# Double-buffered xBC projection weights, with the xBC projections, their evacuations, the first conv taps and the rms broadcast issued earlier

A Trainium2 kernel in raw Bass, reviewed for correctness before it was run.

## The reference

~~~python
import numpy as np
import jax
import jax.numpy as jnp
def _softmax(x, axis=-1):
    return jax.nn.softmax(x, axis=axis)
def _gelu(x):
    return jax.nn.gelu(x, approximate=True)
def _silu(x):
    return jax.nn.silu(x)
def _sigmoid(x):
    return jax.nn.sigmoid(x)
def _layernorm(x, axis=-1, eps=1e-5):
    m = jnp.mean(x, axis=axis, keepdims=True)
    v = jnp.var(x, axis=axis, keepdims=True)
    return (x - m) / jnp.sqrt(v + eps)
def _scatter_add(tgt, idx, src, axis=0):
    return tgt.at[idx].add(src)
def _segment_sum(src, seg, n):
    return jax.ops.segment_sum(src, seg, n)
kernel_name = 'mk_conv_seq_d1_conv_nchw128_0a5bc7'
def setup_inputs(seed: int = 0):
    np.random.seed(seed)
    _w = jnp.asarray
    def _rec_inputs():
        import jax
        import jax.numpy as jnp
        _gk = jax.random.key(seed)
        x = -0.0002928 + 1 * jax.random.normal(jax.random.fold_in(_gk, 1), (8, 128, 64, 64), jnp.float32)
        return x
    x = _rec_inputs()
    def _L0_conv_setup():
        import jax, jax.numpy as jnp
        import numpy as np
        from jax import lax
        B, C, H, W = (8, 128, 64, 64)
        DS, HD = (64, 32)
        DIN = 2 * C
        NH = DIN // HD
        DCONV = 4
        CONVCH = DIN + 2 * DS
        NBR = 5
        GN_GROUPS = 8
        TEMP = 10000.0
        def _perms():
            idx = np.arange(H * W).reshape(H, W)
            row = idx.reshape(-1)
            col = idx.T.reshape(-1)
            sh = idx.copy()
            sh[1::2] = sh[1::2, ::-1]
            sv = idx.T.copy()
            sv[1::2] = sv[1::2, ::-1]
            perms = [row, col, sh.reshape(-1), sv.reshape(-1)]
            return ([jnp.asarray(p) for p in perms], [jnp.asarray(np.argsort(p)) for p in perms])
        PERMS, INVS = _perms()
        def _pos_emb():
            half = C // 2
            dim_t = TEMP ** (np.arange(0, half, 2, dtype=np.float32) / half)
            ph = np.arange(H, dtype=np.float32)[:, None] / dim_t
            pw = np.arange(W, dtype=np.float32)[:, None] / dim_t
            eh = np.stack([np.sin(ph), np.cos(ph)], 2).reshape(H, -1)[:, :half]
            ew = np.stack([np.sin(pw), np.cos(pw)], 2).reshape(W, -1)[:, :C - half]
            emb = np.concatenate([np.broadcast_to(eh[:, None, :], (H, W, half)), np.broadcast_to(ew[None, :, :], (H, W, C - half))], -1)
            return jnp.asarray(emb.transpose(2, 0, 1))
        POS = _pos_emb()
        def _mamba(u, Wi, cw, Alog, dtb, Dp, nw, Wo):
            b, L, _ = u.shape
            zxbcdt = u @ Wi
            z = zxbcdt[..., :DIN]
            xBC = zxbcdt[..., DIN:DIN + CONVCH]
            dt = zxbcdt[..., DIN + CONVCH:]
            xBC = lax.conv_general_dilated(xBC, cw[:, None, :], (1,), [(DCONV - 1, 0)], dimension_numbers=('NWC', 'WIO', 'NWC'), feature_group_count=CONVCH)
            xBC = jax.nn.silu(xBC)
            xh = xBC[..., :DIN].reshape(b, L, NH, HD)
            Bm = xBC[..., DIN:DIN + DS]
            Cm = xBC[..., DIN + DS:]
            dt = jax.nn.softplus(dt + dtb)
            dA = jnp.exp(dt * -jnp.exp(Alog))
            def step(h, inp):
                dA_t, dt_t, x_t, B_t, C_t = inp
                h = dA_t[:, :, None, None] * h + (dt_t[:, :, None] * x_t)[..., None] * B_t[:, None, None, :]
                y = jnp.einsum('bhdn,bn->bhd', h, C_t)
                return (h, y)
            xs = (dA.transpose(1, 0, 2), dt.transpose(1, 0, 2), xh.transpose(1, 0, 2, 3), Bm.transpose(1, 0, 2), Cm.transpose(1, 0, 2))
            h0 = jnp.zeros((b, NH, HD, DS), u.dtype)
            _, ys = lax.scan(step, h0, xs)
            y = ys.transpose(1, 0, 2, 3) + Dp[None, None, :, None] * xh
            y = y.reshape(b, L, DIN) * jax.nn.silu(z)
            y = y * lax.rsqrt(jnp.mean(y * y, -1, keepdims=True) + 1e-05) * nw
            return y @ Wo
        def _forward(x, pos_proj_w, local_w, W_in, conv_w, A_log, dt_bias, Dp, norm_w, W_out, se_w1, se_b1, se_w2, se_b2, proj_w, gn_gamma, gn_beta):
            xp = x + jnp.einsum('chw,oc->ohw', POS.astype(x.dtype), pos_proj_w)[None]
            local = jax.nn.gelu(lax.conv_general_dilated(xp, local_w, (1, 1), 'SAME', dimension_numbers=('NCHW', 'OIHW', 'NCHW'), feature_group_count=C))
            seq = xp.reshape(B, C, H * W).transpose(0, 2, 1)
            branches = [local]
            for i in range(4):
                u = jnp.take(seq, PERMS[i], axis=1)
                y = _mamba(u, W_in[i], conv_w[i], A_log[i], dt_bias[i], Dp[i], norm_w[i], W_out[i])
                y = jnp.take(y, INVS[i], axis=1)
                branches.append(y.transpose(0, 2, 1).reshape(B, C, H, W))
            stacked = jnp.stack(branches, 1)
            desc = stacked.mean(axis=(2, 3, 4))
            wts = jax.nn.sigmoid(jax.nn.gelu(desc @ se_w1 + se_b1) @ se_w2 + se_b2)
            fused = (stacked * wts[:, :, None, None, None]).sum(1)
            concat = stacked.reshape(B, NBR * C, H, W)
            proj = jnp.einsum('bihw,oi->bohw', concat, proj_w)
            g = proj.reshape(B, GN_GROUPS, -1)
            g = (g - g.mean(-1, keepdims=True)) * lax.rsqrt(g.var(-1, keepdims=True) + 1e-05)
            proj = jax.nn.gelu(g.reshape(B, C, H, W) * gn_gamma[None, :, None, None] + gn_beta[None, :, None, None])
            return x + fused + proj
        key = jax.random.key(seed)
        ks = jax.random.split(key, 20)
        n = lambda k, s, sc: jax.random.normal(k, s, jnp.float32) * sc
        return {'x': n(ks[0], (B, C, H, W), 1.0), 'pos_proj_w': n(ks[1], (C, C), C ** (-0.5)), 'local_w': n(ks[2], (C, 1, 3, 3), 0.2), 'W_in': n(ks[3], (4, C, DIN + CONVCH + NH), C ** (-0.5)), 'conv_w': n(ks[4], (4, DCONV, CONVCH), 0.3), 'A_log': n(ks[5], (4, NH), 0.5), 'dt_bias': n(ks[6], (4, NH), 0.5), 'Dp': n(ks[7], (4, NH), 1.0), 'norm_w': jnp.ones((4, DIN), jnp.float32) + n(ks[8], (4, DIN), 0.02), 'W_out': n(ks[9], (4, DIN, C), DIN ** (-0.5)), 'se_w1': n(ks[10], (NBR, 2), 0.5), 'se_b1': n(ks[11], (2,), 0.1), 'se_w2': n(ks[12], (2, NBR), 0.5), 'se_b2': n(ks[13], (NBR,), 0.1), 'proj_w': n(ks[14], (C, NBR * C), (NBR * C) ** (-0.5)), 'gn_gamma': jnp.ones((C,), jnp.float32), 'gn_beta': jnp.zeros((C,), jnp.float32)}
    _L0_conv_all = _L0_conv_setup()
    _L0_conv_in = {k: v for k, v in _L0_conv_all.items() if k in ('pos_proj_w', 'local_w', 'W_in', 'conv_w', 'A_log', 'dt_bias', 'Dp', 'norm_w', 'W_out', 'se_w1', 'se_b1', 'se_w2', 'se_b2', 'proj_w', 'gn_gamma', 'gn_beta', )}
    del _L0_conv_all
    return {
        "x": x,
        "L0_conv_pos_proj_w": _L0_conv_in["pos_proj_w"],
        "L0_conv_local_w": _L0_conv_in["local_w"],
        "L0_conv_W_in": _L0_conv_in["W_in"],
        "L0_conv_conv_w": _L0_conv_in["conv_w"],
        "L0_conv_A_log": _L0_conv_in["A_log"],
        "L0_conv_dt_bias": _L0_conv_in["dt_bias"],
        "L0_conv_Dp": _L0_conv_in["Dp"],
        "L0_conv_norm_w": _L0_conv_in["norm_w"],
        "L0_conv_W_out": _L0_conv_in["W_out"],
        "L0_conv_se_w1": _L0_conv_in["se_w1"],
        "L0_conv_se_b1": _L0_conv_in["se_b1"],
        "L0_conv_se_w2": _L0_conv_in["se_w2"],
        "L0_conv_se_b2": _L0_conv_in["se_b2"],
        "L0_conv_proj_w": _L0_conv_in["proj_w"],
        "L0_conv_gn_gamma": _L0_conv_in["gn_gamma"],
        "L0_conv_gn_beta": _L0_conv_in["gn_beta"],
    }
def reference(x, L0_conv_pos_proj_w, L0_conv_local_w, L0_conv_W_in, L0_conv_conv_w, L0_conv_A_log, L0_conv_dt_bias, L0_conv_Dp, L0_conv_norm_w, L0_conv_W_out, L0_conv_se_w1, L0_conv_se_b1, L0_conv_se_w2, L0_conv_se_b2, L0_conv_proj_w, L0_conv_gn_gamma, L0_conv_gn_beta):
    import jax
    import jax.numpy as jnp
    def _L0_conv_ref(x, pos_proj_w, local_w, W_in, conv_w, A_log, dt_bias, Dp, norm_w, W_out, se_w1, se_b1, se_w2, se_b2, proj_w, gn_gamma, gn_beta):
        import jax, jax.numpy as jnp
        import numpy as np
        from jax import lax
        B, C, H, W = (8, 128, 64, 64)
        DS, HD = (64, 32)
        DIN = 2 * C
        NH = DIN // HD
        DCONV = 4
        CONVCH = DIN + 2 * DS
        NBR = 5
        GN_GROUPS = 8
        TEMP = 10000.0
        def _perms():
            idx = np.arange(H * W).reshape(H, W)
            row = idx.reshape(-1)
            col = idx.T.reshape(-1)
            sh = idx.copy()
            sh[1::2] = sh[1::2, ::-1]
            sv = idx.T.copy()
            sv[1::2] = sv[1::2, ::-1]
            perms = [row, col, sh.reshape(-1), sv.reshape(-1)]
            return ([jnp.asarray(p) for p in perms], [jnp.asarray(np.argsort(p)) for p in perms])
        PERMS, INVS = _perms()
        def _pos_emb():
            half = C // 2
            dim_t = TEMP ** (np.arange(0, half, 2, dtype=np.float32) / half)
            ph = np.arange(H, dtype=np.float32)[:, None] / dim_t
            pw = np.arange(W, dtype=np.float32)[:, None] / dim_t
            eh = np.stack([np.sin(ph), np.cos(ph)], 2).reshape(H, -1)[:, :half]
            ew = np.stack([np.sin(pw), np.cos(pw)], 2).reshape(W, -1)[:, :C - half]
            emb = np.concatenate([np.broadcast_to(eh[:, None, :], (H, W, half)), np.broadcast_to(ew[None, :, :], (H, W, C - half))], -1)
            return jnp.asarray(emb.transpose(2, 0, 1))
        POS = _pos_emb()
        def _mamba(u, Wi, cw, Alog, dtb, Dp, nw, Wo):
            b, L, _ = u.shape
            zxbcdt = u @ Wi
            z = zxbcdt[..., :DIN]
            xBC = zxbcdt[..., DIN:DIN + CONVCH]
            dt = zxbcdt[..., DIN + CONVCH:]
            xBC = lax.conv_general_dilated(xBC, cw[:, None, :], (1,), [(DCONV - 1, 0)], dimension_numbers=('NWC', 'WIO', 'NWC'), feature_group_count=CONVCH)
            xBC = jax.nn.silu(xBC)
            xh = xBC[..., :DIN].reshape(b, L, NH, HD)
            Bm = xBC[..., DIN:DIN + DS]
            Cm = xBC[..., DIN + DS:]
            dt = jax.nn.softplus(dt + dtb)
            dA = jnp.exp(dt * -jnp.exp(Alog))
            def step(h, inp):
                dA_t, dt_t, x_t, B_t, C_t = inp
                h = dA_t[:, :, None, None] * h + (dt_t[:, :, None] * x_t)[..., None] * B_t[:, None, None, :]
                y = jnp.einsum('bhdn,bn->bhd', h, C_t)
                return (h, y)
            xs = (dA.transpose(1, 0, 2), dt.transpose(1, 0, 2), xh.transpose(1, 0, 2, 3), Bm.transpose(1, 0, 2), Cm.transpose(1, 0, 2))
            h0 = jnp.zeros((b, NH, HD, DS), u.dtype)
            _, ys = lax.scan(step, h0, xs)
            y = ys.transpose(1, 0, 2, 3) + Dp[None, None, :, None] * xh
            y = y.reshape(b, L, DIN) * jax.nn.silu(z)
            y = y * lax.rsqrt(jnp.mean(y * y, -1, keepdims=True) + 1e-05) * nw
            return y @ Wo
        def _forward(x, pos_proj_w, local_w, W_in, conv_w, A_log, dt_bias, Dp, norm_w, W_out, se_w1, se_b1, se_w2, se_b2, proj_w, gn_gamma, gn_beta):
            xp = x + jnp.einsum('chw,oc->ohw', POS.astype(x.dtype), pos_proj_w)[None]
            local = jax.nn.gelu(lax.conv_general_dilated(xp, local_w, (1, 1), 'SAME', dimension_numbers=('NCHW', 'OIHW', 'NCHW'), feature_group_count=C))
            seq = xp.reshape(B, C, H * W).transpose(0, 2, 1)
            branches = [local]
            for i in range(4):
                u = jnp.take(seq, PERMS[i], axis=1)
                y = _mamba(u, W_in[i], conv_w[i], A_log[i], dt_bias[i], Dp[i], norm_w[i], W_out[i])
                y = jnp.take(y, INVS[i], axis=1)
                branches.append(y.transpose(0, 2, 1).reshape(B, C, H, W))
            stacked = jnp.stack(branches, 1)
            desc = stacked.mean(axis=(2, 3, 4))
            wts = jax.nn.sigmoid(jax.nn.gelu(desc @ se_w1 + se_b1) @ se_w2 + se_b2)
            fused = (stacked * wts[:, :, None, None, None]).sum(1)
            concat = stacked.reshape(B, NBR * C, H, W)
            proj = jnp.einsum('bihw,oi->bohw', concat, proj_w)
            g = proj.reshape(B, GN_GROUPS, -1)
            g = (g - g.mean(-1, keepdims=True)) * lax.rsqrt(g.var(-1, keepdims=True) + 1e-05)
            proj = jax.nn.gelu(g.reshape(B, C, H, W) * gn_gamma[None, :, None, None] + gn_beta[None, :, None, None])
            return x + fused + proj
        return _forward(x, pos_proj_w, local_w, W_in, conv_w, A_log, dt_bias, Dp, norm_w, W_out, se_w1, se_b1, se_w2, se_b2, proj_w, gn_gamma, gn_beta)
    def _gn(v, G=32, eps=1e-5):
        B_, C_, H_, W_ = v.shape
        g = v.reshape(B_, G, C_ // G, H_, W_)
        m = jnp.mean(g, axis=(2, 3, 4), keepdims=True)
        s = jnp.var(g, axis=(2, 3, 4), keepdims=True)
        return ((g - m) / jnp.sqrt(s + eps)).reshape(v.shape)
    def _ln_c(v, eps=1e-6):
        m = jnp.mean(v, axis=1, keepdims=True)
        s = jnp.var(v, axis=1, keepdims=True)
        return (v - m) / jnp.sqrt(s + eps)
    def _ln_t(v, eps=1e-5):
        m = jnp.mean(v, axis=-1, keepdims=True)
        s = jnp.var(v, axis=-1, keepdims=True)
        return (v - m) / jnp.sqrt(s + eps)
    def _to_tokens(v):
        B_, C_, H_, W_ = v.shape
        return v.reshape(B_, C_, H_ * W_).transpose(0, 2, 1)
    def _from_tokens(t, like):
        B_, C_, H_, W_ = like.shape
        return t.transpose(0, 2, 1).reshape(B_, C_, H_, W_)
    x = _L0_conv_ref(x, L0_conv_pos_proj_w, L0_conv_local_w, L0_conv_W_in, L0_conv_conv_w, L0_conv_A_log, L0_conv_dt_bias, L0_conv_Dp, L0_conv_norm_w, L0_conv_W_out, L0_conv_se_w1, L0_conv_se_b1, L0_conv_se_w2, L0_conv_se_b2, L0_conv_proj_w, L0_conv_gn_gamma, L0_conv_gn_beta)
    return x
_drawn_inputs = setup_inputs
def setup_inputs(seed=0):
    import zlib
    import numpy as np
    out = dict(_drawn_inputs(seed))
    spreads = {'L0_conv_gn_gamma': (1.0, 0.2), 'L0_conv_gn_beta': (0.0, 0.1)}
    factors = {'L0_conv_norm_w': 4.268,
     'L0_conv_se_w1': 8.0,
     'L0_conv_se_b1': 8.0,
     'L0_conv_se_w2': 8.0,
     'L0_conv_se_b2': 3.279}
    for name, (base, spread) in spreads.items():
        noise = np.random.default_rng([zlib.crc32(name.encode()), seed]).standard_normal(out[name].shape)
        drawn = base * np.exp(spread * noise) if base else spread * noise
        out[name] = jnp.asarray(drawn.astype(out[name].dtype))
    for name, factor in factors.items():
        out[name] = (out[name] * factor).astype(out[name].dtype)
    return out
~~~

## The kernel before

This version passed the check below.

Parts that the change does not touch are left out, as marked.

~~~python
from contextlib import ExitStack
import numpy as np
import concourse.bass as bass
from concourse import mybir
F32 = mybir.dt.float32
BF16 = mybir.dt.bfloat16
ALU = mybir.AluOpType
ACT = mybir.ActivationFunctionType
AX_X = mybir.AxisListType.X
BATCH, CH, HEIGHT, WIDTH = 8, 128, 64, 64
PIX = HEIGHT * WIDTH
DIRS = 4
STATE = 64
HEADS, HEAD = 8, 32
INNER = HEADS * HEAD
CONV = INNER + 2 * STATE
XBLK = CONV // 128
TAPS = 4
CHUNK = 128
TILE = 512
CPT = TILE // CHUNK
TPD = PIX // TILE
TILES = DIRS * TPD
NCHUNK = PIX // CHUNK
BRANCHES = 5
GROUP = CH // 8
REP = 4
SPLIT = 3
EPS = 1e-5
C_IDENT, C_TRI, C_LAST, C_GROUP, C_POS = 0, 128, 256, 384, 512
C_SEL, C_NEG, C_FLAG, C_GE1, C_GE2, C_GE0 = 576, 608, 640, 680, 681, 682
C_COLS = 683
V_ALOG, V_DTB, V_DP, V_W1, V_B1, V_W2, V_B2 = 0, 32, 64, 96, 106, 108, 118
V_COLS = 123
def shape_constants():
# ... lines 36 to 40 left out
    t[:, C_GROUP:C_GROUP + 128] = (i[:, None] // GROUP == i[None, :] // GROUP) / GROUP
    half = CH // 2
    freq = 10000.0 ** (np.arange(0, half, 2, dtype=np.float32) / half)
    ph = np.arange(HEIGHT, dtype=np.float32)[:, None] / freq
    emb = np.stack([np.sin(ph), np.cos(ph)], 2).reshape(HEIGHT, -1).T
# ... lines 46 to 58 left out
def build(nc, a, out):
    ctx = ExitStack()
    with ctx:
        def sb(name, shape, dt=F32):
            return ctx.enter_context(nc.sbuf_tensor(name, shape, dt))
        def sem(name):
            return ctx.enter_context(nc.semaphore(name))
        useq = sb("useq", [128, DIRS * PIX])
        local = sb("local", [128, PIX])
        arena1 = sb("arena1", [128, PIX])
        arena2 = sb("arena2", [128, 3 * (3 + TILE) + 6 * TILE])
        csp = sb("csp", [128, PIX], BF16)
        sel = sb("sel", [128, DIRS * HEADS], BF16)
        ident_b = sb("ident_b", [128, 128], BF16)
        later = sb("later", [128, 128], BF16)
        neg = sb("neg", [128, DIRS * HEADS], BF16)
        const = sb("const", [128, C_COLS])
        vbc = sb("vbc", [128, V_COLS])
        ones = sb("ones", [128, 128])
        dt_tok = sb("dt_tok", [128, DIRS * NCHUNK * HEADS])
        wdt_tok = sb("wdt_tok", [128, DIRS * NCHUNK * HEADS])
        dec_bc = sb("dec_bc", [128, DIRS * NCHUNK * 4])
        wz = sb("wz", [128, INNER])
        sel_e = sb("sel_e", [128, DIRS * INNER], BF16)
        wo_all = sb("wo_all", [128, DIRS * 2 * CH])
        wdt = sb("wdt", [128, DIRS * 32])
        wx = sb("wx", [128, CONV])
        wo = sb("wo", [128, 2 * CH])
        taps = sb("taps", [128, DIRS * XBLK * TAPS])
        lw = sb("lw", [128, 9])
        pw_t = sb("pw_t", [128, BRANCHES * CH])
        posw_t = sb("posw_t", [128, CH])
        pos = sb("pos", [128, 2 * 64])
        gnp = sb("gnp", [128, 2])
        nw_t = sb("nw_t", [128, 8])
        d_col = sb("d_col", [128, DIRS * 2])
        dirpar = sb("dirpar", [128, 2])
        sums = sb("sums", [128, BRANCHES * TPD])
        small = sb("small", [128, 64])
        xs = sb("xs", [128, 2 * CPT * CONV])
        c_low = sb("c_low", [64, 2 * CPT * CHUNK])
        xbg = sb("xbg", [128, 2 * 448])
        xdt = sb("xdt", [128, 2 * INNER])
        xw = sb("xw", [128, 2 * INNER])
        xd = sb("xd", [128, 2 * INNER])
        thz = sb("thz", [128, TILE])
        gate = sb("gate", [128, 2 * TILE])
        ecs = sb("ecs", [128, 2 * TILE])
        y1 = sb("y1", [128, INNER])
        y2 = sb("y2", [128, 2 * INNER])
        ygs = [sb(f"yg{n}", [128, 2 * TILE]) for n in range(2)]
        sq = sb("sq", [128, 2 * TILE])
        var = sb("var", [128, CPT])
        rms = sb("rms", [128, CPT])
        half_pow = sb("half_pow", [128, CPT])
        rbc = sb("rbc", [128, TILE])
        st = sb("st", [128, 2 * CHUNK])
        st_dec = sb("st_dec", [128, CHUNK])
        ps = ctx.enter_context(nc.psum_tensor("ps", [128, 8 * 512], F32))
        def bank(n, lo=0, hi=512):
            return ps[:, 512 * n + lo:512 * n + hi]
        B_PX, B_T, B_D, B_Y, B_PZ, B_S = 0, 1, 2, 4, 6, 7
# ... lines 121 to 123 left out
        RAW = 3 + TILE
        raw = arena2[:, 0:3 * RAW].rearrange("p (j t) -> p j t", j=XBLK)
        conv = arena2[:, 3 * RAW:3 * RAW + 3 * TILE].rearrange("p (j t) -> p j t", j=XBLK)
        tanh = arena2[:, 3 * RAW + 3 * TILE:3 * RAW + 6 * TILE].rearrange("p (j t) -> p j t", j=XBLK)
        y_banks = ps[:, 512 * B_Y:512 * B_Y + 1024].rearrange("p (m t) -> p m t", m=2)
        seq = useq[:, :].rearrange("p (d n) -> p d n", d=DIRS)
        work1, work2 = arena1[:, :], arena2[:, 0:PIX]
        vrow = arena2[0:1, 128:128 + V_COLS]
        S = {n: sem(n) for n in (
            "phase", "loaded", "setup_step", "x_loaded", "prep_step", "local_step", "scan_step",
            "post_step", "proj_ready", "proj_evac", "fuse_step", "stored", "part_ready",
            "wx_loaded", "wz_loaded", "wo_loaded", "xbc_ready", "z_ready", "e_ready",
            "xbc_evac", "thz_ready", "gate_done", "ecs_ready", "first_tap", "tap_done", "conv_done", "tanh_done",
            "silu_done", "tbank_ready", "d_ready", "xbg_ready", "l_ready", "x_ready", "m_ready",
            "st_ready", "sdec_ready", "s_upd", "b_done", "y1_done", "ysum_done", "y3_done", "yg_ready",
            "sq_ready", "ss_ready", "ss_evac", "var_done", "r_ready", "rbc_mm", "rbc_ready", "out_ready",
            "o_evac", "stat_step", "wdt_step", "settled")}
        SETUP_BARS, BATCH_BARS = 7, 17
# ... lines 142 to 149 left out
        def alive(t):
            return not isinstance(t, int) or 0 <= t < TILES
        def first(t):
            return isinstance(t, int) and t == 0
        def lagged(t, c, lag):
            return (t, c - lag) if c >= lag else (t - 1, c - lag + CPT)
        def tile_no(b, t):
            return b * TILES + t
        def chunk_no(b, t, c):
            return (b * TILES + t) * CPT + c
        def earlier(eng, name, b, t, c, lag):
            if not (first(t) and c < lag):
                eng.wait_ge(S[name], chunk_no(b, t, c) - lag + 1)
        def heads(ap, n=HEAD):
            p, h = ap.shape
            return ap.unsqueeze(2).broadcast_to([p, h, n])
        def by_head(ap):
            return ap.rearrange("p (h d) -> p h d", h=HEADS)
        def table(tab, t, c, n=HEADS):
            ap = tab[:, bass.ds((t * CPT + c) * n, n)]
            return heads(ap)
        P_USES = {B_PX: (("xbc", 1, 0), ("xbc", 2, 0), ("xbc", 0, 1), ("out", 0, -2)),
                  B_PZ: (("z", 0, -1), ("e", 1, -1), ("z", 1, -1), ("e", 0, 0))}
        READ_OUT = {"xbc": ("xbc_evac", XBLK), "out": ("o_evac", 1),
                    "z": ("gate_done", 2), "e": ("ecs_ready", 2)}
        def p_wait(pe, b, i, kind, part=0):
            uses = [u for us in P_USES.values() if (kind, part) in [x[:2] for x in us] for u in us]
            at = [u[:2] for u in uses].index((kind, part))
            for back in range(1, 4 * len(uses)):
                k, body = (at - back) % len(uses), i + (at - back) // len(uses)
                name, part_, lag = uses[k]
                if alive(body + lag):
                    evac, per = READ_OUT[name]
                    pe.wait_ge(S[evac], per * tile_no(b, body + lag) + part_ + 1)
                    return
        RING = 2 * CPT
        def slot(odd, c, lag=0):
            return (CPT * odd + c - lag) % RING
        def xs_of(s):
            return xs[:, s * CONV:s * CONV + CONV].rearrange("p (j t) -> p j t", j=XBLK)
        def c_of(s):
            return c_low[:, s * CHUNK:s * CHUNK + CHUNK]
        def pair_of(ap, c):
            return ap[:, TILE * (c // 2):TILE * (c // 2) + TILE].rearrange("p (m t) -> p m t", m=2)[
                :, :, CHUNK * (c % 2):CHUNK * (c % 2) + CHUNK]
        def two(ap):
# ... lines 196 to 206 left out
        def sp_setup(sp):
            L = S["loaded"]
# ... lines 209 to 216 left out
            sp.dma_start(small[:, 0:32].rearrange("p (d n) -> p d n", d=DIRS),
                         w_in[:, :, INNER + CONV:INNER + CONV + HEADS]).then_inc(L, 16)
            sp.dma_start(wo_all[:, :].rearrange("p (d m o) -> p d m o", d=DIRS, m=2),
                         a["W_out"].rearrange("d (m k) o -> k d m o", m=2)).then_inc(L, 16)
            sp.dma_start(lw[:, :], a["local_w"].rearrange("c u i j -> c (u i j)")).then_inc(L, 16)
            sp.dma_start(gnp[:, 0:1], a["gn_gamma"].rearrange("(c o) -> c o", o=1)).then_inc(L, 16)
            sp.dma_start(gnp[:, 1:2], a["gn_beta"].rearrange("(c o) -> c o", o=1)).then_inc(L, 16)
            sp.dma_start(arena1[:, 0:640], a["proj_w"]).then_inc(L, 16)
            sp.dma_start(arena1[:, 640:768], a["pos_proj_w"]).then_inc(L, 16)
            sp.dma_start(arena1[0:8, 768:896], a["norm_w"].rearrange("d (m k) -> (d m) k", m=2)).then_inc(L, 16)
            sp.dma_start(arena1[0:16, 1024:1024 + CONV], a["conv_w"].rearrange("d k c -> (d k) c")).then_inc(L, 16)
            sp.wait_ge(L, 16 * 17)
            for n in range(SETUP_BARS):
                barrier(sp, n)
        def sp_body(sp, b, t, odd):
            i = t + 1
            if alive(t - 1):
                if not first(t - 1):
                    sp.wait_ge(S["out_ready"], tile_no(b, t - 1))
                    settle(sp)
                sp.dma_start(wo[:, :], wo_all[:, bass.ds((t - 1) // TPD * 2 * CH, 2 * CH)]).then_inc(S["wo_loaded"], 16)
            if alive(i + 1):
                if not first(i + 1):
                    sp.wait_ge(S["xbc_ready"], 3 * tile_no(b, i + 1))
                    settle(sp)
                load_w(sp, i + 1, wx, INNER, INNER + CONV, "wx_loaded")
            if alive(i):
                if not first(i):
                    sp.wait_ge(S["z_ready"], 2 * tile_no(b, i))
                    settle(sp)
                load_w(sp, i, wz, 0, INNER, "wz_loaded")
        def load_w(sp, i, dst, lo, hi, name):
            d = i // TPD
            w = a["W_in"][d, :, lo:hi] if isinstance(d, int) else \
                a["W_in"][bass.ds(d, 1), :, lo:hi].rearrange("d c n -> c (d n)")
            sp.dma_start(dst[:, :], w).then_inc(S[name], 16)
        def sp_program(sp):
            sp_setup(sp)
            with sp.Fori(0, BATCH) as b:
                x_img = a["x"][bass.ds(b, 1)].rearrange("b c h w -> c (b h w)")
                sp.dma_start(seq[:, 0, :], x_img).then_inc(S["x_loaded"], 16)
                sp.wait_ge(S["x_loaded"], 32 * b + 16)
                settle(sp)
                for n in range(15):
                    bar(sp, b, n)
                run_tiles(sp, b, sp_body)
                bar(sp, b, 15)
                sp.dma_start(work2, x_img).then_inc(S["x_loaded"], 16)
                sp.wait_ge(S["x_loaded"], 32 * b + 32)
                out_img = out[bass.ds(b, 1)].rearrange("b c h w -> c (b h w)")
                for q in range(4):
                    sp.wait_ge(S["part_ready"], 4 * b + q + 1)
                    sp.dma_start(out_img[:, q * 1024:(q + 1) * 1024], work2[:, q * 1024:(q + 1) * 1024])\
                        .then_inc(S["stored"], 16)
                sp.wait_ge(S["stored"], 64 * b + 64)
                settle(sp)
                bar(sp, b, 16)
        def pe_setup(pe):
            barrier(pe, 0)
            mm = nc.tensor
            for k in range(BRANCHES):
                mm.transpose(bank(k, 0, 128), arena1[:, 128 * k:128 * k + 128], ident)
            mm.transpose(bank(5, 0, 128), arena1[:, 640:768], ident)
            mm.transpose(bank(6, 0, 8), arena1[0:8, 768:896], ident[0:8, 0:8])
            for j in range(XBLK):
                mm.transpose(bank(6, 16 + 16 * j, 32 + 16 * j), arena1[0:16, 1024 + 128 * j:1152 + 128 * j],
                             ident[0:16, 0:16])
            mm.matmul(bank(7, 0, V_COLS), ones[0:1, :], vrow[0:1, :], start=True, stop=True)
            barrier(pe, 1)
            barrier(pe, 2)
            mm.matmul(bank(0, 0, 64), posw_t[0:64, :], const[0:64, C_POS:C_POS + 64], start=True, stop=True)
            mm.matmul(bank(1, 0, 64), posw_t[64:128, :], const[64:128, C_POS:C_POS + 64], start=True, stop=True)
            for n in range(3, SETUP_BARS):
                barrier(pe, n)
        def pe_prep(pe, b):
            mm = nc.tensor
            bar(pe, b, 0)
            bar(pe, b, 1)
            bar(pe, b, 2)
            for q in range(TPD):
                for d in range(DIRS):
                    mm.matmul(ps[32 * d:32 * d + 32, 512 * q:512 * q + 512], wdt[:, 32 * d:32 * d + 32],
                              seq[:, d, 512 * q:512 * q + 512], start=True, stop=True)
            bar(pe, b, 3)
            bar(pe, b, 4)
# ... lines 302 to 307 left out
                mm.transpose(ps[:, 128 * j:128 * j + 128], work1[:, 128 * j:128 * j + 128], ident)
            bar(pe, b, 8)
            bar(pe, b, 9)
            for q in range(2):
                mm.matmul(bank(q), const[:, C_LAST:C_LAST + 128], wdt_tok[:, 512 * q:512 * q + 512],
                          start=True, stop=True)
            for n in range(10, 15):
                bar(pe, b, n)
        def pe_body(pe, b, t, odd):
            mm = nc.tensor
            i = t + 1
            for c in range(CPT):
                if c == 3 and alive(t - 1):
                    pe.wait_ge(S["sq_ready"], CPT * tile_no(b, t))
                    pe.wait_ge(S["xbg_ready"], chunk_no(b, t, 3) if alive(t) else chunk_no(b, t, 0))
                    for j in range(CPT):
                        for m in range(2):
                            last = mm.matmul(bank(B_T, 448 + j, 449 + j),
                                             sq[:, TILE * m + CHUNK * j:TILE * m + CHUNK * j + CHUNK],
                                             ones[:, 0:1], start=(m == 0), stop=(m == 1))
                    last.then_inc(S["ss_ready"], 1)
                if alive(t):
                    chunk_head(pe, b, t, c, slot(odd, c))
                if c == 0 and alive(t - 2):
                    pe.wait_ge(S["r_ready"], tile_no(b, t - 2) + 1)
                    pe.wait_ge(S["s_upd"], chunk_no(b, t, 0) - 1 if alive(t - 1) else chunk_no(b, t - 1, 0))
                    for j in range(CPT):
                        last = mm.matmul(bank(B_S, CHUNK * j, CHUNK * j + CHUNK),
                                         rms[:, j:j + 1].broadcast_to([128, 128]), ident, start=True, stop=True)
                    last.then_inc(S["rbc_mm"], 1)
                tb, cb = lagged(t, c, 1)
                if alive(tb):
                    if c == 0 and alive(t - 2):
                        pe.wait_ge(S["rbc_ready"], tile_no(b, t - 2) + 1)
                    chunk_tail(pe, b, tb, cb, slot(odd, c, 1))
                if c == 0:
                    project_xbc(pe, b, i, 1)
                    project_z(pe, b, i, t, 0)
                if c == 1:
                    project_xbc(pe, b, i, 2)
                    spread_cs(pe, b, i, t, 1)
                if c == 2:
                    project_xbc(pe, b, i + 1, 0)
                    project_z(pe, b, i, t, 1)
                if c == 3:
                    if alive(t - 1):
                        pe.wait_ge(S["wo_loaded"], 16 * tile_no(b, t - 1) + 16)
                        p_wait(pe, b, i, "out")
                        for m in range(2):
                            last = mm.matmul(bank(B_PX), wo[:, 128 * m:128 * m + 128],
                                             ygs[1 - odd][:, TILE * m:TILE * m + TILE],
                                             start=(m == 0), stop=(m == 1))
                        last.then_inc(S["out_ready"], 1)
                    spread_cs(pe, b, i, i, 0)
        def project_xbc(pe, b, i, j):
            if not alive(i):
                return
            n = tile_no(b, i)
            if j == 0:
                pe.wait_ge(S["wx_loaded"], 16 * n + 16)
            p_wait(pe, b, i - 1 if j == 0 else i, "xbc", j)
            nc.tensor.matmul(bank(B_PX), wx[:, 128 * j:128 * j + 128], useq[:, bass.ds(i * TILE, TILE)],
                             start=True, stop=True).then_inc(S["xbc_ready"], 1)
        def project_z(pe, b, i, tile, pair):
            if not alive(tile):
                return
            n = tile_no(b, tile)
            if pair == 0:
                pe.wait_ge(S["wz_loaded"], 16 * n + 16)
            p_wait(pe, b, i, "z", pair)
            for m in range(2):
                last = nc.tensor.matmul(bank(B_PZ, 256 * m, 256 * m + 256), wz[:, 128 * m:128 * m + 128],
                                        useq[:, bass.ds(tile * TILE + 256 * pair, 256)], start=True, stop=True)
            last.then_inc(S["z_ready"], 1)
        def spread_cs(pe, b, i, tile, pair):
            if not alive(tile):
                return
            p_wait(pe, b, i, "e", pair)
            d = tile // TPD
            for m in range(2):
                last = nc.tensor.matmul(bank(B_PZ, 256 * m, 256 * m + 256),
                                        sel_e[:, bass.ds(d * INNER + 128 * m, 128)],
                                        csp[:, bass.ds(tile % TPD * TILE + 256 * pair, 256)],
                                        start=True, stop=True)
            last.then_inc(S["e_ready"], 1)
        def chunk_head(pe, b, t, c, at):
            mm = nc.tensor
            k = chunk_no(b, t, c)
            pe.wait_ge(S["silu_done"], k + 1)
# ... lines 397 to 400 left out
            mm.matmul(bank(B_T, 320, 448), xs_of(at)[0:64, 2, :], c_of(at),
                      start=True, stop=True).then_inc(S["tbank_ready"], 1)
            earlier(pe, "l_ready", b, t, c, 1)
            d = t // TPD
            cols = csp[:, bass.ds(t % TPD * TILE + c * CHUNK, CHUNK)]
            for q in range(2):
                for h in range(4):
                    mm.matmul(bank(B_D + q, 128 * h, 128 * h + 128),
                              sel[:, bass.ds(d * HEADS + 4 * q + h, 1)].broadcast_to([128, 128]), cols,
                              start=(h == 0), stop=False, skip_group_check=True)
                mm.matmul(bank(B_D + q), ident_b[:, :], later[:, :].unsqueeze(1).broadcast_to([128, 4, 128]),
                          start=False, stop=False, skip_group_check=True)
                last = mm.matmul(bank(B_D + q), cols,
                                 neg[:, bass.ds(d * HEADS + 4 * q, 4)].unsqueeze(2).broadcast_to([128, 4, 128]),
                                 start=False, stop=True, skip_group_check=True)
            last.then_inc(S["d_ready"], 1)
        def chunk_tail(pe, b, t, c, at):
            mm = nc.tensor
            k = chunk_no(b, t, c)
            pe.wait_ge(S["x_ready"], k + 1)
            earlier(pe, "s_upd", b, t, c, 1)
            for m in range(2):
                last = mm.matmul(bank(B_S, 0, CHUNK)[64 * m:64 * m + 64],
                                 buf(xbg, c, 448)[:, 256:320], buf(xw, c, INNER)[:, 128 * m:128 * m + 128],
                                 start=True, stop=True)
            last.then_inc(S["st_ready"], 1)
            pe.wait_ge(S["m_ready"], k + 1)
            earlier(pe, "ysum_done", b, t, c, 1)
            for h in range(HEADS):
                q = h % 4
                mm.matmul(ps[32 * q:32 * q + 32, 512 * (B_Y + h // 4):512 * (B_Y + h // 4) + CHUNK],
                          buf(xdt, c, INNER)[:, HEAD * h:HEAD * h + HEAD], mix[:, c % 2, h, :],
                          start=True, stop=True)
            mm.matmul(bank(B_Y, 128, 256), buf(st, c, CHUNK)[0:64, :], c_of(at),
                      start=True, stop=True)
            mm.matmul(bank(B_Y + 1, 128, 256), buf(st, c, CHUNK)[64:128, :], xs_of(at)[64:128, 2, :],
                      start=True, stop=True).then_inc(S["b_done"], 1)
        def image_rows(d, q):
            v = seq[:, d, :].rearrange("p (a b) -> p a b", b=64)
# ... lines 440 to 446 left out
            hi, lo = 63 - 8 * q, 63 - 8 * q - 8
            back = v[:, 1::2, hi:lo:-1] if lo >= 0 else v[:, 1::2, hi::-1]
            return [(v[:, 0::2, 8 * q:8 * q + 8].rearrange("p w h -> p h w"), slice(0, 8), slice(0, 64, 2)),
                    (back.rearrange("p w h -> p h w"), slice(0, 8), slice(1, 64, 2))]
        POST = 14
        def step(eng, b, n):
            eng.wait_ge(S["post_step"], POST * b + n)
        def pe_post(pe, b):
            mm = nc.tensor
            bar(pe, b, 15)
            for q in range(TPD):
# ... lines 458 to 461 left out
                for d in range(DIRS):
                    for src, rows, cols in image_rows(d, q):
                        mm.matmul(o[:, rows, cols], pw_t[:, 128 * (d + 1):128 * (d + 2)], src,
                                  start=(d == 0), stop=False, skip_group_check=True)
                mm.matmul(bank(q % 4), pw_t[:, 0:128], local[:, 512 * q:512 * q + 512], start=False, stop=True,
                          skip_group_check=True).then_inc(S["proj_ready"], 1)
            step(pe, b, 1)
            mm.matmul(bank(4, 0, BRANCHES), ones[:, :], small[:, 0:5], start=True, stop=True)\
                .then_inc(S["post_step"], 1)
            step(pe, b, 9)
            mm.matmul(bank(5, 0, 1), const[:, C_GROUP:C_GROUP + 128], small[:, 20:21], start=True, stop=True)\
                .then_inc(S["post_step"], 1)
            step(pe, b, 12)
            mm.matmul(bank(6, 0, 1), const[:, C_GROUP:C_GROUP + 128], small[:, 24:25], start=True, stop=True)\
                .then_inc(S["post_step"], 1)
            bar(pe, b, 16)
# ... lines 478 to 492 left out
        def act_prep(act, b):
# ... lines 494 to 500 left out
            P_ = S["prep_step"]
# ... lines 502 to 517 left out
            for m in range(2):
                half = slice(64 * m, 64 * m + 64)
                act.activation(dec_bc[half, :].rearrange("p (k h) -> p k h", h=4),
                               ps[half, 0:1024].rearrange("p (k h) -> p k h", h=HEADS)[:, :, 4 * m:4 * m + 4], ACT.Exp)
            bar(act, b, 11)
            bar(act, b, 12)
# ... lines 524 to 528 left out
        def act_body(act, b, t, odd):
            i = t + 1
            for c in range(CPT):
                if c == 3 and alive(t - 1):
                    n = tile_no(b, t - 1)
                    act.wait_ge(S["ss_ready"], n + 1)
                    if alive(t):
                        act.wait_ge(S["tbank_ready"], chunk_no(b, t, 3) + 1)
                    if not first(t - 1):
                        act.wait_ge(S["r_ready"], n)
                    act.activation(var[:, :], bank(B_T, 448, 448 + CPT), ACT.Copy, scale=1.0 / INNER)\
                        .then_inc(S["ss_evac"], 1)
                k = chunk_no(b, t, c)
                if alive(t):
                    act.wait_ge(S["tbank_ready"], k + 1)
                    earlier(act, "x_ready", b, t, c, 2)
                    earlier(act, "st_ready", b, t, c, 2)
                    earlier(act, "m_ready", b, t, c, 2)
                    act.activation(buf(xbg, c, 448), bank(B_T, 0, 448), ACT.Copy).then_inc(S["xbg_ready"], 1)
                if c == 0 and alive(t - 2):
                    n = tile_no(b, t - 2)
                    act.wait_ge(S["rbc_mm"], n + 1)
                    if not first(t - 2):
                        act.wait_ge(S["o_evac"], n)
                    act.activation(rbc[:, :], bank(B_S), ACT.Copy).then_inc(S["rbc_ready"], 1)
                if alive(t):
                    act.wait_ge(S["d_ready"], k + 1)
                    act.activation(decay[:, c % 2].rearrange("p h t -> p (h t)"), ps[:, 512 * B_D:512 * B_D + 1024],
                                   ACT.Exp).then_inc(S["l_ready"], 1)
                tq, cq = lagged(t, c, 3)
                if alive(tq):
                    act.wait_ge(S["yg_ready"], chunk_no(b, tq, cq) + 1)
                    if not first(tq):
                        act.wait_ge(S["ss_ready"], tile_no(b, tq))
                    sl = slice(CHUNK * cq, CHUNK * cq + CHUNK)
                    act.activation(two(sq[:, :])[:, :, sl],
                                   two(ygs[odd if c >= 3 else 1 - odd][:, :])[:, :, sl], ACT.Square)\
                        .then_inc(S["sq_ready"], 1)
                if c < XBLK and alive(i):
                    n = tile_no(b, i)
                    act.wait_ge(S["conv_done"], 3 * n + c + 1)
                    if not first(i):
                        act.wait_ge(S["silu_done"], CPT * n)
                    act.activation(tanh[:, c, :], conv[:, c, :], ACT.Tanh).then_inc(S["tanh_done"], 1)
                if c == 0:
                    evac_xbc(act, b, i, 1)
                    first_tap(act, b, i, 1)
                    tanh_z(act, b, t, 0)
                if c == 1:
                    evac_xbc(act, b, i, 2)
                    first_tap(act, b, i, 2)
                    exp_cs(act, b, t, 1)
                if c == 2:
                    evac_xbc(act, b, i + 1, 0)
                    tanh_z(act, b, t, 1)
                if c == 3:
                    exp_cs(act, b, i, 0)
        def evac_xbc(act, b, i, j):
            if not alive(i):
                return
            n = tile_no(b, i)
            act.wait_ge(S["xbc_ready"], 3 * n + j + 1)
            if not first(i):
                act.wait_ge(S["conv_done"], 3 * n + j - 2)
            act.activation(raw[:, j, 3:3 + TILE], bank(B_PX), ACT.Copy).then_inc(S["xbc_evac"], 1)
        def first_tap(act, b, i, j):
            if not alive(i):
                return
            n = XBLK * tile_no(b, i) + j
            if not first(i):
                act.wait_ge(S["silu_done"], CPT * tile_no(b, i))
            act.wait_ge(S["xbc_evac"], n + 1)
            act.activation(conv[:, j, :], raw[:, j, 0:TILE], ACT.Copy,
                           scale=taps[:, bass.ds(i // TPD * XBLK * TAPS + j * TAPS, 1)]).then_inc(S["first_tap"], 1)
        def tanh_z(act, b, tile, pair):
            if not alive(tile):
                return
            n = tile_no(b, tile)
            act.wait_ge(S["z_ready"], 2 * n + pair + 1)
            if not (first(tile) and pair == 0):
                act.wait_ge(S["gate_done"], 2 * n + pair)
            act.activation(thz[:, :], bank(B_PZ), ACT.Tanh, scale=0.5).then_inc(S["thz_ready"], 1)
        def exp_cs(act, b, tile, pair):
            if not alive(tile):
                return
            n = tile_no(b, tile)
            act.wait_ge(S["e_ready"], 2 * n + pair + 1)
            if not first(tile):
                act.wait_ge(S["y1_done"], CPT * n - CPT + 2 * pair + 2)
            act.activation(ecs[:, TILE * pair:TILE * pair + TILE], bank(B_PZ), ACT.Exp).then_inc(S["ecs_ready"], 1)
        def act_post(act, b):
            bar(act, b, 15)
# ... lines 621 to 639 left out
        def dve_setup(dve):
# ... lines 641 to 650 left out
            v.tensor_copy(nw_t[:, :], bank(6, 0, 8))
            v.tensor_scalar(taps[:, :].rearrange("p (d j k) -> p d j k", d=DIRS, j=XBLK),
                            bank(6, 16, 64).rearrange("p (j d k) -> p d j k", j=XBLK, d=DIRS), 0.5, None, ALU.mult)
            v.tensor_copy(vbc[:, :], bank(7, 0, V_COLS))
            for q in range(4):
# ... lines 656 to 682 left out
        def dve_prep(dve, b):
# ... lines 684 to 686 left out
            LS = S["local_step"]
# ... lines 688 to 696 left out
            for dh in (-1, 0, 1):
                for dw in (-1, 0, 1):
                    if dh == 0 and dw == 0:
                        continue
                    h0, h1 = max(0, -dh), 64 - max(0, dh)
# ... lines 702 to 712 left out
            SC = S["scan_step"]
# ... lines 714 to 749 left out
            bar(dve, b, 14)
        def dve_body(dve, b, t, odd):
            i = t + 1
            for c in range(CPT):
                tb, cb = lagged(t, c, 1)
                if c == 0:
                    tap(dve, b, i, c, 0)
                    scale_out(dve, b, t - 2)
                if c < XBLK:
                    tap(dve, b, i, c, 1)
                else:
                    silu(dve, b, i, 0, odd)
                    silu(dve, b, i, 1, odd)
                carry_state(dve, b, tb, cb)
                if c < XBLK:
                    tap(dve, b, i, c, 2)
                if c == 1:
# ... lines 767 to 769 left out
                y_carried(dve, b, tb, cb)
                if c < XBLK:
                    tap(dve, b, i, c, 3)
                else:
                    silu(dve, b, i, 2, odd)
                y_sum(dve, b, tb, cb)
                if c < XBLK:
                    keep_tail(dve, b, i, c)
                else:
                    silu(dve, b, i, 3, odd)
                mix_chunk(dve, b, t, c)
        def carry_state(dve, b, t, c):
# ... lines 782 to 805 left out
        def y_sum(dve, b, t, c):
# ... lines 807 to 809 left out
            dve.wait_ge(S["y1_done"], chunk_no(b, t, c) + 1)
            nc.vector.tensor_tensor(two(buf(y2, c, INNER)), y_banks[:, :, 0:128], two(y1[:, :]), ALU.add)\
                .then_inc(S["ysum_done"], 1)
        def scale_out(dve, b, tile):
            if not alive(tile):
                return
            n = tile_no(b, tile)
            dve.wait_ge(S["out_ready"], n + 1)
            dve.wait_ge(S["rbc_ready"], n + 1)
            nc.vector.scalar_tensor_tensor(useq[:, bass.ds(tile * TILE, TILE)], bank(B_PX), 1.0, rbc[:, :],
                                           ALU.mult, ALU.mult, accum_out=sums[:, bass.ds(TPD + tile, 1)])\
                .then_inc(S["o_evac"], 1)
        def tap(dve, b, i, j, k):
# ... lines 823 to 827 left out
            if k == 0:
                dve.wait_ge(S["xbc_evac"], n + 1)
                if not first(i):
                    dve.wait_ge(S["conv_done"], n - 2)
                    dve.wait_ge(S["silu_done"], CPT * tile_no(b, i))
                v.tensor_scalar(conv[:, j, :], raw[:, j, 0:TILE], w, None, ALU.mult).then_inc(S["tap_done"], 1)
                return
            if k == 1 and j > 0:
                dve.wait_ge(S["first_tap"], 2 * tile_no(b, i) + j)
            else:
                taps_before = (0, TAPS - 1, 2 * TAPS - 2)[j]
# ... lines 839 to 841 left out
        def keep_tail(dve, b, i, j):
            if not alive(i):
                return
            nc.vector.tensor_scalar(raw[:, j, 0:3], raw[:, j, TILE:TILE + 3],
                                    const[:, bass.ds(C_FLAG + i + 1, 1)], None, ALU.mult)\
                .then_inc(S["conv_done"], 1)
        def gate_z(dve, b, tile, pair):
            if not alive(tile):
                return
# ... lines 851 to 854 left out
            nc.vector.scalar_tensor_tensor(gate[:, TILE * pair:TILE * pair + TILE], thz[:, :], 1.0, bank(B_PZ),
                                           ALU.add, ALU.mult).then_inc(S["gate_done"], 1)
        def silu(dve, b, i, c, odd):
            if not alive(i):
                return
# ... lines 860 to 882 left out
        def dve_post(dve, b):
            v = nc.vector
            bar(dve, b, 15)
            P_ = S["post_step"]
# ... lines 887 to 893 left out
            SS = S["fuse_step"]
# ... lines 895 to 933 left out
            FS = S["tap_done_post"]
# ... lines 935 to 959 left out
        def pool_prep(pool, b):
# ... lines 961 to 967 left out
            for n in range(2, 15):
                bar(pool, b, n)
        def pool_body(pool, b, t, odd):
            g = nc.gpsimd
            for c in range(CPT):
# ... lines 973 to 1042 left out
_INS = ["x", "L0_conv_pos_proj_w", "L0_conv_local_w", "L0_conv_W_in", "L0_conv_conv_w", "L0_conv_A_log",
        "L0_conv_dt_bias", "L0_conv_Dp", "L0_conv_norm_w", "L0_conv_W_out", "L0_conv_se_w1", "L0_conv_se_b1",
        "L0_conv_se_w2", "L0_conv_se_b2", "L0_conv_proj_w", "L0_conv_gn_gamma", "L0_conv_gn_beta"]
def kernel(**inputs):
# ... lines 1047 to 1050 left out
    for name in _INS:
        arr = np.ascontiguousarray(inputs[name])
        arrays[f"in_{name}_dram"] = arr
        aps[name.replace("L0_conv_", "")] = nc.dram_tensor(
            f"in_{name}_dram", arr.shape, mybir.dt.from_np(arr.dtype), kind="ExternalInput").ap()
    arrays["shape_const_dram"] = shape_constants()
    aps["shape_const"] = nc.dram_tensor("shape_const_dram", (128, C_COLS), F32, kind="ExternalInput").ap()
    out = nc.dram_tensor("out_0_dram", (BATCH, CH, HEIGHT, WIDTH), F32, kind="ExternalOutput").ap()
# ... lines 1059 to 1062 left out
~~~

## The change

The change gives the xBC weight tile `wx` two halves, so that the weights of a tile can be fetched while the previous tile's are still in use. With that freedom, blocks 0 and 1 of the next tile are projected earlier, and the ScalarE evacuations follow. The first conv taps for blocks 1 and 2 move ahead of the square and the tanh. The rms broadcast matmul moves in front of the chunk head on TensorE, so the output scaling is not held up.

~~~diff
--- before.py
+++ after.py
@@ -81,9 +81,9 @@
         wz = sb("wz", [128, INNER])
         sel_e = sb("sel_e", [128, DIRS * INNER], BF16)
         wo_all = sb("wo_all", [128, DIRS * 2 * CH])
         wdt = sb("wdt", [128, DIRS * 32])
-        wx = sb("wx", [128, CONV])
+        wx = sb("wx", [128, 2 * CONV])
         wo = sb("wo", [128, 2 * CH])
         taps = sb("taps", [128, DIRS * XBLK * TAPS])
         lw = sb("lw", [128, 9])
         pw_t = sb("pw_t", [128, BRANCHES * CH])
@@ -167,9 +167,9 @@
             return ap.rearrange("p (h d) -> p h d", h=HEADS)
         def table(tab, t, c, n=HEADS):
             ap = tab[:, bass.ds((t * CPT + c) * n, n)]
             return heads(ap)
-        P_USES = {B_PX: (("xbc", 1, 0), ("xbc", 2, 0), ("xbc", 0, 1), ("out", 0, -2)),
+        P_USES = {B_PX: (("xbc", 2, 0), ("xbc", 0, 1), ("xbc", 1, 1), ("out", 0, -2)),
                   B_PZ: (("z", 0, -1), ("e", 1, -1), ("z", 1, -1), ("e", 0, 0))}
         READ_OUT = {"xbc": ("xbc_evac", XBLK), "out": ("o_evac", 1),
                     "z": ("gate_done", 2), "e": ("ecs_ready", 2)}
         def p_wait(pe, b, i, kind, part=0):
@@ -235,22 +235,22 @@
                     sp.wait_ge(S["out_ready"], tile_no(b, t - 1))
                     settle(sp)
                 sp.dma_start(wo[:, :], wo_all[:, bass.ds((t - 1) // TPD * 2 * CH, 2 * CH)]).then_inc(S["wo_loaded"], 16)
             if alive(i + 1):
-                if not first(i + 1):
-                    sp.wait_ge(S["xbc_ready"], 3 * tile_no(b, i + 1))
+                if not (isinstance(i, int) and i <= 0):
+                    sp.wait_ge(S["xbc_ready"], XBLK * tile_no(b, i))
                     settle(sp)
-                load_w(sp, i + 1, wx, INNER, INNER + CONV, "wx_loaded")
+                load_w(sp, i + 1, wx[:, (1 - odd) * CONV:(2 - odd) * CONV], INNER, INNER + CONV, "wx_loaded")
             if alive(i):
                 if not first(i):
                     sp.wait_ge(S["z_ready"], 2 * tile_no(b, i))
                     settle(sp)
-                load_w(sp, i, wz, 0, INNER, "wz_loaded")
+                load_w(sp, i, wz[:, :], 0, INNER, "wz_loaded")
         def load_w(sp, i, dst, lo, hi, name):
             d = i // TPD
             w = a["W_in"][d, :, lo:hi] if isinstance(d, int) else \
                 a["W_in"][bass.ds(d, 1), :, lo:hi].rearrange("d c n -> c (d n)")
-            sp.dma_start(dst[:, :], w).then_inc(S[name], 16)
+            sp.dma_start(dst, w).then_inc(S[name], 16)
         def sp_program(sp):
             sp_setup(sp)
             with sp.Fori(0, BATCH) as b:
                 x_img = a["x"][bass.ds(b, 1)].rearrange("b c h w -> c (b h w)")
@@ -325,30 +325,30 @@
                             last = mm.matmul(bank(B_T, 448 + j, 449 + j),
                                              sq[:, TILE * m + CHUNK * j:TILE * m + CHUNK * j + CHUNK],
                                              ones[:, 0:1], start=(m == 0), stop=(m == 1))
                     last.then_inc(S["ss_ready"], 1)
-                if alive(t):
-                    chunk_head(pe, b, t, c, slot(odd, c))
                 if c == 0 and alive(t - 2):
                     pe.wait_ge(S["r_ready"], tile_no(b, t - 2) + 1)
                     pe.wait_ge(S["s_upd"], chunk_no(b, t, 0) - 1 if alive(t - 1) else chunk_no(b, t - 1, 0))
                     for j in range(CPT):
                         last = mm.matmul(bank(B_S, CHUNK * j, CHUNK * j + CHUNK),
                                          rms[:, j:j + 1].broadcast_to([128, 128]), ident, start=True, stop=True)
                     last.then_inc(S["rbc_mm"], 1)
+                if alive(t):
+                    chunk_head(pe, b, t, c, slot(odd, c))
                 tb, cb = lagged(t, c, 1)
                 if alive(tb):
                     if c == 0 and alive(t - 2):
                         pe.wait_ge(S["rbc_ready"], tile_no(b, t - 2) + 1)
                     chunk_tail(pe, b, tb, cb, slot(odd, c, 1))
                 if c == 0:
-                    project_xbc(pe, b, i, 1)
+                    project_xbc(pe, b, i, i, 2, odd)
                     project_z(pe, b, i, t, 0)
                 if c == 1:
-                    project_xbc(pe, b, i, 2)
+                    project_xbc(pe, b, i, i + 1, 0, 1 - odd)
                     spread_cs(pe, b, i, t, 1)
                 if c == 2:
-                    project_xbc(pe, b, i + 1, 0)
+                    project_xbc(pe, b, i, i + 1, 1, 1 - odd)
                     project_z(pe, b, i, t, 1)
                 if c == 3:
                     if alive(t - 1):
                         pe.wait_ge(S["wo_loaded"], 16 * tile_no(b, t - 1) + 16)
@@ -358,17 +358,18 @@
                                              ygs[1 - odd][:, TILE * m:TILE * m + TILE],
                                              start=(m == 0), stop=(m == 1))
                         last.then_inc(S["out_ready"], 1)
                     spread_cs(pe, b, i, i, 0)
-        def project_xbc(pe, b, i, j):
-            if not alive(i):
-                return
-            n = tile_no(b, i)
+        def project_xbc(pe, b, i, tile, j, half):
+            if not alive(tile):
+                return
+            n = tile_no(b, tile)
             if j == 0:
                 pe.wait_ge(S["wx_loaded"], 16 * n + 16)
-            p_wait(pe, b, i - 1 if j == 0 else i, "xbc", j)
-            nc.tensor.matmul(bank(B_PX), wx[:, 128 * j:128 * j + 128], useq[:, bass.ds(i * TILE, TILE)],
-                             start=True, stop=True).then_inc(S["xbc_ready"], 1)
+            p_wait(pe, b, i, "xbc", j)
+            nc.tensor.matmul(bank(B_PX), wx[:, half * CONV + 128 * j:half * CONV + 128 * j + 128],
+                             useq[:, bass.ds(tile * TILE, TILE)], start=True, stop=True)\
+                .then_inc(S["xbc_ready"], 1)
         def project_z(pe, b, i, tile, pair):
             if not alive(tile):
                 return
             n = tile_no(b, tile)
@@ -554,8 +555,10 @@
                 if alive(t):
                     act.wait_ge(S["d_ready"], k + 1)
                     act.activation(decay[:, c % 2].rearrange("p h t -> p (h t)"), ps[:, 512 * B_D:512 * B_D + 1024],
                                    ACT.Exp).then_inc(S["l_ready"], 1)
+                if c < 2:
+                    first_tap(act, b, i, c + 1)
                 tq, cq = lagged(t, c, 3)
                 if alive(tq):
                     act.wait_ge(S["yg_ready"], chunk_no(b, tq, cq) + 1)
                     if not first(tq):
@@ -570,17 +573,15 @@
                     if not first(i):
                         act.wait_ge(S["silu_done"], CPT * n)
                     act.activation(tanh[:, c, :], conv[:, c, :], ACT.Tanh).then_inc(S["tanh_done"], 1)
                 if c == 0:
-                    evac_xbc(act, b, i, 1)
-                    first_tap(act, b, i, 1)
+                    evac_xbc(act, b, i, 2)
                     tanh_z(act, b, t, 0)
                 if c == 1:
-                    evac_xbc(act, b, i, 2)
-                    first_tap(act, b, i, 2)
+                    evac_xbc(act, b, i + 1, 0)
                     exp_cs(act, b, t, 1)
                 if c == 2:
-                    evac_xbc(act, b, i + 1, 0)
+                    evac_xbc(act, b, i + 1, 1)
                     tanh_z(act, b, t, 1)
                 if c == 3:
                     exp_cs(act, b, i, 0)
         def evac_xbc(act, b, i, j):
~~~

## The check

The check is the build for the chip, then a run in the instruction-level simulator with its race detector on. The run must end, and the outputs must be finite and agree with the reference within bounds. The ways it can end:

A. it passes
B. a data race: two accesses to the same memory (SBUF, PSUM or DRAM) that nothing orders, a PSUM bank conflict among them
C. a semaphore race: a wait that different increments can meet, or an increment or clear that is not ordered with a wait and can change what the wait sees
D. deadlock or hang: instructions wait on each other for ever, whether the build finds the cycle, the simulator stops, or the run times out
E. NaN or inf turns up in an output or on the way
F. wrong values: finite, but they differ from the reference by more than the check allows
G. a read of memory that was never written or still holds another tile's data, or an access out of bounds
H. the build refuses the kernel: no space, an operand or instruction that the hardware rules do not allow, or a check of the builder such as low-precision accumulation
I. the chip stops the program with an error

## The review, before the run

**wx halves (safe as data).** In body t, SP loads tile t+2 into half `1 - odd`. PE reads it in that body with `1 - odd`, and in the next body as tile `i` with that body's `odd`, which is the same half. The reload waits for `XBLK * tile_no(b, i)`, meaning every projection up to tile i-1, the half's previous owner. For `i <= 0` the previous owner is in the last batch, behind the barriers.

**wx_loaded (least trusted).** Both halves share one semaphore, and PE waits for `16 * n + 16`.
- The old load of tile i+1 waited for `3 * tile_no(b, i + 1)`. That covered all projections of tile i, and PE had already waited on tile i's DMA before them. Only one load was ever in flight.
- Now take b = 0. At t = -2 SP issues the load of tile 0 with no wait. The `wo` and `wz` branches are dead there.
- At t = -1, i = 0, so the new guard skips the wait. The load of tile 1 goes out at once on the same semaphore.
- PE's first wait is `wx_loaded >= 16`. Either DMA's 16 increments, or a mix of both, can meet it, while tile 0's half may not have landed.
- At t = 0 the load of tile 2 waits only for `xbc_ready >= 3`. PE reaches that at body -1, c = 0, before its `wx_loaded >= 32` wait at c = 1. Loads 1 and 2 can overlap as well.
- From t = 1 on, SP has passed the previous body's `z_ready` wait. PE reaches that at c = 2, after its wx wait at c = 1, so steady state is serial.
- The prologue recurs in every batch.

The Trainium skill's page "DMA: Bandwidth & Descriptors" says DMAs of one issuing engine do not complete in order, and asks for one semaphore per in-flight slot. The other load semaphores here are either serialised (`wo_loaded`, `wz_loaded`, `x_loaded`) or waited at their full total (`loaded`, `stored`).

**B_PX bank (safe).** PE now issues xbc2(i), xbc0(i+1), xbc1(i+1), out(t-1). `P_USES` lists exactly these with lags 0, 1, 1, -2, and every call passes the body's `i`. For xbc2(i), the predecessor is out(t-2), waited by `o_evac`. In the prologue, xbc2(0) falls back to xbc1(0), waited as `xbc_evac >= 2`. ACT evacuates in the same order, so the counts stay monotone.

**raw and conv (safe).** `evac_xbc(i + 1, 0)` at c = 1 needs `conv_done` of tile i, block 0, which `keep_tail` gives at c = 0. Block 1 at c = 2 needs `keep_tail` at c = 1. The tanh waits just before them are at least as strong. `first_tap(i, 1)` reads what was evacuated in the previous body, and `first_tap(i, 2)` what was evacuated at c = 0. Both keep their `xbc_evac` and `silu_done` waits, so `conv` is not overwritten while the previous tile's silu reads it.

**Waiting cycles.** ACT waits earlier for all four silus of tile t. DVE finishes these in body t-1, and they do not need ACT's body t, so there is no cycle. The rbc matmul before `chunk_head` needs `s_upd` of chunk (t-1, 2), from the previous body. It also needs `r_ready` of tile t-2, set in code that is not shown. If GpSimd produced it only after chunk (t, 0) of `xbg`, PE would block itself. ACT evacuates the sum of squares at c = 3 of body t-1, so an earlier place is likely. Banks B_S, B_T and B_D are distinct, so the swap opens no PSUM conflict.

**Space (safe).** `wx` grows by 1536 bytes per partition. The visible tiles total about 211 KB of the about 212,800 bytes usable, which is tight but fits.

**Numerics (safe).** The arithmetic is unchanged.

Chances: A 20%, B 7%, C 60%, D 9%, E 0.5%, F 1%, G 0.5%, H 1.5%, I 0.5%.

Forecast: C

## The result

The version failed with a semaphore race.

~~~text
SemaphoreRace: PE (I-696) waits for semaphore $113 wx_loaded >= 16, which can be met by SP (I-214) (incremented it to 16) and also by SP (I-215) (incremented it to 32): on hardware the wait may pass after either.
~~~

## The repair

A later version passed the same check. Against the failing version:

~~~diff
--- before.py
+++ after.py
@@ -233,18 +233,21 @@
             if alive(t - 1):
                 if not first(t - 1):
                     sp.wait_ge(S["out_ready"], tile_no(b, t - 1))
                     settle(sp)
                 sp.dma_start(wo[:, :], wo_all[:, bass.ds((t - 1) // TPD * 2 * CH, 2 * CH)]).then_inc(S["wo_loaded"], 16)
             if alive(i + 1):
                 if not (isinstance(i, int) and i <= 0):
                     sp.wait_ge(S["xbc_ready"], XBLK * tile_no(b, i))
                     settle(sp)
+                if not first(i + 1):
+                    sp.wait_ge(S["wx_loaded"], 16 * tile_no(b, i + 1))
+                    settle(sp)
                 load_w(sp, i + 1, wx[:, (1 - odd) * CONV:(2 - odd) * CONV], INNER, INNER + CONV, "wx_loaded")
             if alive(i):
                 if not first(i):
                     sp.wait_ge(S["z_ready"], 2 * tile_no(b, i))
                     settle(sp)
                 load_w(sp, i, wz[:, :], 0, INNER, "wz_loaded")
         def load_w(sp, i, dst, lo, hi, name):
             d = i // TPD
             w = a["W_in"][d, :, lo:hi] if isinstance(d, int) else \
~~~

## Why

**The fault.** Both halves of `wx` are filled under one semaphore, `wx_loaded`. PE tells the fills apart only by count: `pe.wait_ge(S["wx_loaded"], 16 * n + 16)`. That works only if the load of tile n+1 cannot add to the semaphore before the load of tile n has landed. The change removed what kept them apart.

Before the change, SP waited for `3 * tile_no(b, i + 1)` on `xbc_ready`, unless `first(i + 1)`. For tile 1 of batch 0 that is 3, all three projections of tile 0. PE passes its wait for tile 0's weights before the first of those, so tile 1's load came after that wait.

The new guard is `if not (isinstance(i, int) and i <= 0):`, and the wait behind it counts only to `XBLK * tile_no(b, i)`. That is right for the buffer, since the half being refilled last served tile i-1. It says nothing about tile i's load, which may still be in flight.

**The order of events, batch 0.** The line that starts `run_tiles` is left out, but tile 0's block 0 is projected as `i + 1` and so needs a body at t = -2.
- t = -2, i = -1: SP issues the load of tile 0 without a wait. The `wo` and `wz` branches are dead.
- t = -1, i = 0: the guard skips the wait again, and the `wo` branch is dead. SP issues the load of tile 1 right behind it.
- PE, projecting block 0 of tile 0, has n = 0 and waits for 16.

This matches the message. The wait is `>= 16`; I-214 brings the semaphore to 16 and I-215 to 32. The two numbers are adjacent, and only batch 0 has those totals. That I-214 is tile 0's load and I-215 tile 1's follows from this count; the tool does not name tiles.

By the same reading, tile 2's load at t = 0 is also unordered with tile 1's. Its wait is `xbc_ready >= 3`. PE reaches that count in body -1 at c = 0, before its wait for tile 1's weights at c = 1. The run shown does not report this pair.

**The repair.** The lines that act are `if not first(i + 1):` and `sp.wait_ge(S["wx_loaded"], 16 * tile_no(b, i + 1))`. Before loading tile i+1, unless it is the first of a batch, SP waits until all earlier loads have added their full 16. For tile 1 that is 16 and for tile 2 it is 32, so both pairs are ordered. While PE can be waiting for 16, only tile 0's load can bring the count there.

This is a cure, not a silencing: the count regains its meaning, since at most one `wx` load is in flight. The second buffer keeps its use, because a load may still run while the other half is being read. From t = 1 the new wait adds no order: the previous body's `z_ready` wait already follows PE's wait for the previous `wx` load.

The `xbc_ready` wait above it stays and guards the overwriting of a half. The rest of the change (`P_USES`, the evacuation order, the earlier `first_tap`, the moved rms broadcast) is not touched, and the repaired version passed with all of it.

**Not settled.** The body of `settle` is left out, so what the added `settle(sp)` contributes cannot be read. Two semaphores, one per half, would follow the skill's advice too; not run.

## On a chip

Yes, it can do harm: the Trainium skill's page "DMA: Bandwidth & Descriptors" states that a load adds to its semaphore from up to 16 engines that finish independently, and that with two loads in flight on one semaphore a wait can pass before the first has landed. PE could then multiply with parts of a `wx` half not yet filled, or in a later batch still holding an older tile's weights, giving wrong values with no error. This rests on that page and the code; no chip run is shown.

## The review in hindsight

The review forecast C and named the same semaphore, wait and pair of loads as the tool. The deciding step was to leave the steady state and put numbers into the prologue: "At t = -1, i = 0, so the new guard skips the wait." It then asked what else could bring `wx_loaded` to 16.

It also separated two questions that the same SP wait used to answer: whether the half is free, which the new count settles, and whether the previous load has landed, which it does not. Comparing the old threshold `3 * tile_no(b, i + 1)` with the new one showed that the second order had been lost.

It found the second overlap, of loads 1 and 2, as well. The message does not report that pair, but the added wait covers it. The doubt about a hang over `r_ready` did not come true: the repaired version passed with the rms broadcast still in front of the chunk head.

## What to carry to other kernels

When a single buffer becomes a double buffer, check the load's semaphore apart from the buffer: a wait relaxed to the older owner may also have been what kept two loads from being in flight at once. With two loads in flight on one counting semaphore, a count short of their total does not say which one landed; give each in-flight slot its own semaphore, or wait for the earlier load's full count before issuing the next. Work out the first trips with real numbers, because guards that skip waits in the prologue can open an overlap that the steady state does not have.
